# A change to a kernel

A Trainium2 kernel in Tile for eight cores. Each change is traced through the code before it is run; then its result is given, and at the end why.

## The inputs

From the reference program:

~~~python
kernel_name = 'mk_adj_preln_d4_adj_r2_d4028e'
~~~

The reference program's inputs, by name, type and shape, before any split over the cores:

~~~text
x: bfloat16 [3327, 256]
adj: bfloat16 [3327, 3327]
L0_gnn_W: bfloat16 [256, 256]
L0_gnn_a: bfloat16 [512, 1]
L0_gnn_wtrans: bfloat16 [512, 256]
L1_gnn_W: bfloat16 [256, 256]
L1_gnn_b: bfloat16 [256]
L2_gnn_weight: bfloat16 [256, 256]
L3_gnn_t: bfloat16 [1]
L3_gnn_weight: bfloat16 [256, 256]
~~~

## The kernel

This version passes the check below.

~~~python
from contextlib import ExitStack
from concourse import bass, mybir
from concourse.masks import make_identity
ALU = mybir.AluOpType
ACT = mybir.ActivationFunctionType
AX = mybir.AxisListType
BF = mybir.dt.bfloat16
F32 = mybir.dt.float32
I32 = mybir.dt.int32
N = 3327
D = 256
OWN = 416
NT = 4
SZ = [112, 112, 96, 96]
OFF = [0, 112, 224, 320]
KN = [7, 7, 6, 6]
K0 = [0, 7, 14, 20]
NK = 26
TAIL = 12
SH = 2
RING = 6
PW = 416 + SH
EPS = 1e-5
GROUPS = [list(range(8))]
def input_shard_spec():
    return {}
def kernel(tc, ins, outs):
    nc = tc.nc
    x, adj, out = ins["x"], ins["adj"], outs[0]
    with (
        tc.sbuf_pool(name="sb", bufs=1) as sb,
        tc.sbuf_pool(name="wk", bufs=2) as wk,
        tc.psum_pool(name="ps", bufs=1) as ps,
    ):
        def acc_tile(t, shape, dt, nm):
            return ps.tile(shape, dt, name=nm, tag=f"acc{t}")
        def z_tile(shape, dt, nm):
            return ps.tile(shape, dt, name=nm, tag="z", bufs=2)
        def m_tile(shape, dt, nm):
            return ps.tile(shape, dt, name=nm, tag="m", bufs=2)
        def load_rows(eng, pid, dst, src, f, t, between=None, body_=True, tail_=True):
            body = bass.AP(src, 0, [[NK * f, 128], [f, NK - 1], [1, f]])
            kn = KN[t] - (t == 3)
            rows = body[bass.ds(pid * 16, 16), K0[t]:K0[t] + kn, :].rearrange("p a f -> a p f")
            if body_:
                eng.dma_start(out=dst[0:16 * kn, t, 0:f], in_=rows)
            if t == 3 and tail_:
                tail = bass.AP(src, (NK - 1) * f, [[NK * f, 127], [1, f]])
                last = (pid * OWN + (OWN - 1)) % N
                eng.dma_start(out=dst[80:95, t, 0:f], in_=tail[bass.ds(pid * 16, 15), :])
                if between is not None:
                    between()
                eng.dma_start(out=dst[95:96, t, 0:f], in_=src[bass.ds(last, 1), :])
        front = ExitStack()
        front.enter_context(tc.manual_schedule())
        class Exchange:
            def __init__(self, dst, w):
                self.dst, self.w = dst, w
                self.es = ExitStack()
                self.cc = self.es.enter_context(tc.collective(replica_groups=GROUPS, shared_outs=[dst[:]], sems=NT))
                self.inc = [0] * NT
            def view(self, t):
                return self.dst[:, K0[t]:K0[t] + KN[t], 0:self.w]
            def send(self, t, src):
                self.inc[t] = self.cc.remote_dma_broadcast_einops(
                    self.view(t), src[:SZ[t], 0:self.w], remote_sem=self.cc.sems[t],
                    repeat="R (a p) f -> S (R p) a f", sizes={"p": 16})
            def wait(self, t):
                self.cc.wait_inc(self.cc.sems[t], self.inc[t], acquire=[self.view(t)])
            def close(self):
                self.es.close()
        W0 = sb.tile([128, 2, D], BF, name="W0")
        abc = sb.tile([128, 2, D], BF, name="abc")
        xin = sb.tile([128, NT, D], BF, name="xin")
        A = sb.tile([128, NT, 3328], BF, name="A")
        idf = sb.tile([128, 128], F32, name="idf")
        idb = sb.tile([128, 128], BF, name="idb")
        epst = sb.tile([128, 1], F32, name="epst")
        m1t = sb.tile([128, 1], F32, name="m1t")
        onesW = sb.tile([128, 34], BF, name="onesW")
        onesA, onesR = onesW[:, 2:34], onesW[:, 0:32]
        U2B = sb.tile([128, NK, 32], BF, name="U2B")
        c128 = sb.tile([128, 128], BF, name="c128")
        sel = sb.tile([128, 3], F32, name="sel")
        mv = sb.tile([128, NT, 2], F32, name="mv")
        wh1 = sb.tile([128, NT], F32, name="wh1")
        T = sb.tile([128, NK, OWN], BF, name="T")
        PM = sb.tile([128, 2 * NK + RING, PW], BF, name="PM")
        MP, MM = PM[:, 0:NK], PM[:, NK:2 * NK]
        PX = sb.tile([128, NK + RING, OWN], BF, name="PX")
        rxA = sb.tile([128, NK, D + 2], BF, name="rxA")
        rxB = sb.tile([128, NK, D], BF, name="rxB")
        hM = sb.tile([128, NK, D], BF, name="hM")
        warm = hM[:, 0:2, :].rearrange("p k f -> p (k f)")
        nc.vector.memset(warm, 0.0)
        nc.gpsimd.memset(A[:, 0, N:N + 1], 0.0)
        nc.vector.memset(A[64:128, 3, N:N + 1], 0.0)
        nc.scalar.dma_start(out=W0[:], in_=ins["L0_gnn_W"][:, :].rearrange("(b p) f -> p b f", p=128))
        nc.scalar.dma_start(out=abc[:], in_=ins["L0_gnn_a"][:, :].rearrange("(w f) o -> (o w) f", w=2).partition_broadcast(128))
        nc.scalar.preload_act_table_set("natural_log_exp_and_others")
        pid_s = nc.sync.partition_id()
        pid_a = nc.scalar.partition_id()
        pid_g = nc.gpsimd.partition_id()
        load_rows(nc.sync, pid_s, xin, x, D, 0)
        load_rows(nc.sync, pid_s, A, adj, N, 0)
        load_rows(nc.gpsimd, pid_g, xin, x, D, 1)
        make_identity(nc, idf[:])
        load_rows(nc.scalar, pid_a, xin, x, D, 2)
        load_rows(nc.scalar, pid_a, xin, x, D, 3)
        ex = Exchange(rxA, D + 2)
        def keep_warm(n, src, w):
            for _ in range(n):
                nc.tensor.matmul(w[:], lhsT=src[:, 0:128], rhs=src, start=True, stop=True)
        hot = acc_tile(3, [128, 416], F32, "warmup")
        keep_warm(7, warm[:, 0:416], hot)
        nc.vector.memset(c128[:], 1.0 / 128)
        nc.vector.memset(epst[:], EPS)
        nc.vector.memset(m1t[:], -1.0)
        nc.vector.memset(onesW[:], 0.0)
        nc.vector.memset(onesW[:, 2:3], 1.0)
        nc.vector.memset(mv[:], 1.0)
        nc.gpsimd.memset(wh1[:], 0.0)
        nc.gpsimd.memset(U2B[:], 0.0)
        nc.gpsimd.memset(MP[:, :, 0:1], 1.0)
        nc.gpsimd.memset(A[:, 1:3, N:N + 1], 0.0)
        for t in (1, 2):
            load_rows(nc.sync, pid_s, A, adj, N, t)
        load_rows(nc.sync, pid_s, A, adj, N, 3, body_=False)
        nc.gpsimd.memset(MP[:, :, 1:2], 0.0)
        nc.gpsimd.affine_select(out=MP[:, NK - 1, 0:1], in_=MP[:, NK - 1, 0:1], compare_op=ALU.is_ge, fill=0.0, base=126, pattern=[[0, 1]], channel_multiplier=-1)
        def cols(t):
            return slice(SH + OFF[t], SH + OFF[t] + SZ[t])
        trs = {}
        def transposes(t, tj, tag):
            s = SZ[t]
            At = A[:s, t, :].rearrange("i (P k) -> i k P", k=NK)
            alloc = {"z": z_tile, "m": m_tile}.get(tag) or (lambda *a: acc_tile(tag, *a))
            pt = alloc([128, KN[tj], s], BF, f"tr{t}_{tj}")
            for a in range(KN[tj]):
                nc.tensor.matmul(pt[:, a, :], lhsT=At[:, K0[tj] + a, :], rhs=idb[:s, :s], is_transpose=True, start=True, stop=True)
            trs[t, tj] = pt
        def evac(t, tj, act=False):
            dst = T[:, K0[tj]:K0[tj] + KN[tj], OFF[t]:OFF[t] + SZ[t]]
            if act:
                nc.scalar.copy(dst, trs[t, tj][:])
            else:
                nc.vector.tensor_copy(dst, trs[t, tj][:])
        def mask(t, tj, eng=None):
            ks = slice(K0[tj], K0[tj] + KN[tj])
            (eng or nc.vector).tensor_scalar(out=MP[:, ks, cols(t)], in0=T[:, ks, OFF[t]:OFF[t] + SZ[t]], scalar1=0.0, scalar2=None, op0=ALU.is_gt)
        def strip_sum(pd, c, first, final, ones, src):
            nc.tensor.matmul(pd[32 * c:32 * c + 32, :], lhsT=ones, rhs=src, start=first, stop=final, tile_position=(0, 32 * c), skip_group_check=True)
        def stat(t):
            st = wk.tile([128, 6], F32, name="st")
            nc.vector.bn_stats(out=st[:SZ[t]], in_=xin[:SZ[t], t, :])
            nc.vector.bn_aggr(out=mv[:SZ[t], t, :], in_=st[:SZ[t]])
        lnv = sb.tile([128, NT], F32, name="lnv")
        rstd = sb.tile([128, NT], F32, name="rstd")
        nmr = sb.tile([128, NT], F32, name="nmr")
        mine0 = sb.tile([128, NT, D + 2], BF, name="mine0")
        own2 = sb.tile([128, NT], F32, name="own2")
        wab = sb.tile([128, 2, D], F32, name="wab")
        def inv_std(p):
            nc.scalar.activation(out=lnv[:, p], in_=mv[:, p, 1], func=ACT.Ln, bias=epst[:])
            nc.scalar.activation(out=rstd[:, p], in_=lnv[:, p], func=ACT.Exp, scale=-0.5)
        def shift(p):
            nc.vector.scalar_tensor_tensor(out=nmr[:, p], in0=mv[:, p, 0], scalar=-1.0, in1=rstd[:, p], op0=ALU.mult, op1=ALU.mult)
        def h0(t):
            s = SZ[t]
            nc.scalar.activation(out=mine0[:s, t, 0:D], in_=xin[:s, t, :], func=ACT.Relu, scale=rstd[:s, t:t + 1], bias=nmr[:s, t:t + 1])
        def dot(t, w, out):
            s = SZ[t]
            junk = wk.tile([128, D], F32, name="junk")
            nc.vector.tensor_tensor_reduce(out=junk[:s], in0=mine0[:s, t, 0:D], in1=wab[:s, w, :], scale=1.0, scalar=0.0, op0=ALU.mult, op1=ALU.add, accum_out=out[:s, t:t + 1])
        def split(p, s):
            hi, lo = mine0[:s, p, D], mine0[:s, p, D + 1]
            nc.vector.tensor_copy(hi, own2[:s, p])
            nc.vector.tensor_tensor(out=lo, in0=own2[:s, p], in1=hi, op=ALU.subtract)
        LO, HI = slice(0, 2), slice(2, 4)
        nc.vector.tensor_copy(idb[:], idf[:])
        W0T = wk.tile([128, 2, D], BF, name="W0T", tag="junk")
        acb = wk.tile([128, 4, 128], BF, name="acb", tag="junk")
        pt0 = m_tile([128, 2, D], BF, "pt0")
        for ob in range(2):
            for ib in range(2):
                nc.tensor.matmul(pt0[:, ob, ib * 128:(ib + 1) * 128], lhsT=W0[:, ib, ob * 128:(ob + 1) * 128], rhs=idb[:], is_transpose=True, start=True, stop=True)
        pa = m_tile([128, 4, 128], F32, "pa")
        for w in range(2):
            for b in range(2):
                nc.tensor.matmul(pa[:, 2 * w + b, :], lhsT=abc[:, w, b * 128:(b + 1) * 128], rhs=c128[:], start=True, stop=True)
        keep_warm(3, warm[:, 0:416], hot)
        nc.vector.tensor_copy(W0T[:], pt0[:])
        nc.scalar.copy(acb[:], pa[:])
        pws = {}
        for w in (1, 0):
            pws[w] = m_tile([128, D], F32, "pw")
            for b in range(2):
                nc.tensor.matmul(pws[w][:], lhsT=acb[:, 2 * w + b, :], rhs=W0T[:, b, :], start=(b == 0), stop=(b == 1))
        pcw = z_tile([128, 2, 2], F32, "pcw")
        for ib in range(2):
            for w in range(2):
                for b in range(2):
                    nc.tensor.matmul(pcw[:, ib, w:w + 1], lhsT=W0T[:, b, ib * 128:(ib + 1) * 128], rhs=acb[:, 2 * w + b, 0:1], start=(b == 0), stop=(b == 1))
        wacb = sb.tile([128, 2, 2], BF, name="wacb")
        def norms():
            for w in range(2):
                for b in range(2):
                    wcol = wacb[:, b, w:w + 1]
                    nc.tensor.matmul(pn[:, w:w + 1], lhsT=wcol.to_broadcast([128, 128]), rhs=wcol, start=(w == 0 and b == 0), stop=(b == 1), skip_group_check=True)
        pn = z_tile([128, 2], F32, "pn")
        nrm = sb.tile([128, 2], F32, name="nrm")
        lim = sb.tile([128, 1], F32, name="lim")
        fast = sb.tile([128, 1], F32, name="fast")
        sc = sb.tile([128, 1], F32, name="sc")
        fl = sb.tile([1, 1], I32, name="fl")
        xr = sb.tile([128, NT, D], F32, name="xr")
        Wt = sb.tile([128, 4, D], BF, name="Wt")
        w1bc = sb.tile([128, OWN], F32, name="w1bc")
        rho = sb.tile([128, OWN], BF, name="rho")
        def own_scores(t):
            s = SZ[t]
            nc.tensor.matmul(pb[:, OFF[t]:OFF[t] + s], lhsT=wh1[:s, t:t + 1].to_broadcast([s, 128]), rhs=idf[:s, :s], start=True, stop=True)
        stat(0), stat(1)
        inv_std(LO)
        nc.scalar.copy(wab[:, 1, :], pws[1][:])
        shift(LO)
        nc.vector.tensor_copy(wacb[:], pcw[:])
        keep_warm(2, warm[:, 0:416], hot)
        norms()
        for tj in range(4):
            transposes(0, tj, tj)
        h0(0)
        nc.scalar.copy(wab[:, 0, :], pws[0][:])
        h0(1)
        stat(2)
        stat(3)
        dot(0, 1, own2)
        dot(1, 1, own2)
        inv_std(HI)
        shift(HI)
        split(slice(0, 1), 112)
        h0(2), h0(3)
        ex.send(0, mine0[:, 0])
        nc.gpsimd.memset(A[0:64, 3, N:N + 1], 0.0)
        load_rows(nc.sync, pid_s, A, adj, N, 3, tail_=False)
        evac(0, 0, True)
        transposes(1, 0, "z")
        evac(1, 0, True)
        transposes(1, 1, "z")
        dot(0, 0, wh1)
        dot(1, 0, wh1)
        pb = m_tile([128, OWN], F32, "pb")
        own_scores(0)
        own_scores(1)
        nc.vector.tensor_copy(nrm[:], pn[:])
        nc.vector.scalar_tensor_tensor(out=lim[:], in0=nrm[:, 0:1], scalar=0.64, in1=nrm[:, 1:2], op0=ALU.mult, op1=ALU.add)
        nc.vector.tensor_scalar(out=fast[:], in0=lim[:], scalar1=9.4, scalar2=None, op0=ALU.is_le)
        dot(2, 0, wh1)
        nc.vector.tensor_scalar(out=fl[:], in0=fast[0:1], scalar1=0.5, scalar2=None, op0=ALU.is_lt)
        nc.vector.tensor_scalar(out=sc[:], in0=fast[:], scalar1=-0.2, scalar2=None, op0=ALU.mult)
        dot(3, 0, wh1)
        own_scores(2)
        own_scores(3)
        dot(2, 1, own2)
        dot(3, 1, own2)
        split(slice(1, 2), 112)
        split(HI, 96)
        mask(0, 0, nc.gpsimd)
        ex.send(1, mine0[:, 1])
        ex.send(2, mine0[:, 2])
        ex.send(3, mine0[:, 3])
        nc.gpsimd.memset(Wt[:, 0, 0:2], 0.0)
        evac(0, 1, True)
        transposes(2, 0, 0)
        nc.scalar.activation(out=rho[:], in_=pb[:], func=ACT.Exp, scale=0.8)
        nc.scalar.copy(w1bc[:], pb[:])
        evac(0, 2, True)
        evac(0, 3, True)
        mask(1, 0)
        evac(2, 0)
        mask(2, 0)
        transposes(2, 1, "z")
        nc.vector.tensor_reduce(out=sel[:], in_=idf[:].rearrange("p (c m) -> p m c", m=32)[:, 0:3, :], axis=AX.X, op=ALU.add)
        mask(0, 1)
        for t in range(NT):
            ex.wait(t)
        ex.close()
        flag = nc.values_load(fl[0:1, 0:1], min_val=0, max_val=1)
        with tc.If(flag > 0):
            Ef = rxB[:].rearrange("p k f -> p (k f)").bitcast(F32)
            Xf = hM[:].rearrange("p k f -> p (k f)").bitcast(F32)
            X = Xf.rearrange("p (P k) -> p P k", k=NK)
            E3 = Ef.rearrange("p (k P) -> p k P", k=NK)
            wh2s = sb.tile([128, NK], F32, name="wh2s")
            ext = sb.tile([128, 2, NT], F32, name="ext")
            top = sb.tile([128, 2, NT], F32, name="top")
            nc.vector.tensor_tensor(out=wh2s[:], in0=rxA[:, :, D], in1=rxA[:, :, D + 1], op=ALU.add)
            nc.vector.tensor_tensor(out=E3, in0=idf[:].unsqueeze(1).to_broadcast([128, NK, 128]), in1=wh2s[:].unsqueeze(2).to_broadcast([128, NK, 128]), op=ALU.mult)
            for k in range(0, NK, 4):
                n = min(4, NK - k)
                pz = acc_tile(k // 4 % 2, [128, 4, 128], F32, "pz")
                nc.tensor.matmul(pz[:, 0:n, :].rearrange("p k P -> p (k P)"), lhsT=m1t[:].to_broadcast([128, 128]), rhs=Ef[:, 128 * k:128 * (k + n)], start=True, stop=True)
                nc.scalar.activation(out=X[:, :, k:k + n].rearrange("p P k -> p k P"), in_=pz[:, 0:n, :], func=ACT.Copy, scale=-1.0)
            nc.vector.memset(ext[:], 0.0)
            for t in range(NT):
                s = SZ[t]
                for w in range(2):
                    nc.vector.tensor_scalar(out=Ef[:s], in0=A[:s, t, :], scalar1=0.0, scalar2=1.0, op0=ALU.is_gt, op1=ALU.subtract)
                    nc.vector.scalar_tensor_tensor(out=Ef[:s], in0=Ef[:s], scalar=1e30, in1=Xf[:s], op0=ALU.mult, op1=(ALU.add, ALU.subtract)[w])
                    nc.vector.tensor_reduce(out=ext[:s, w, t:t + 1], in_=Ef[:s], axis=AX.X, op=ALU.max)
            for w in range(2):
                nc.vector.tensor_tensor(out=ext[:, w], in0=wh1[:], in1=ext[:, w], op=(ALU.add, ALU.subtract)[w])
                nc.vector.scalar_tensor_tensor(out=top[:, w], in0=ext[:, w], scalar=0.2, in1=ext[:, w], op0=ALU.mult, op1=ALU.max)
            pts = []
            for w in range(2):
                pt = acc_tile(2 + w, [128, OWN], F32, "pt")
                for t in range(NT):
                    s = SZ[t]
                    nc.tensor.matmul(pt[:, OFF[t]:OFF[t] + s], lhsT=top[:s, w, t:t + 1].to_broadcast([s, 128]), rhs=idf[:s, :s], start=True, stop=True)
                pts.append(pt)
            for k in range(0, NK, 8):
                n = min(8, NK - k)
                full = [128, n, OWN]
                Eg = Ef[:, 0:n * OWN].rearrange("p (k i) -> p k i", i=OWN)
                Xg = Xf[:, 0:n * OWN].rearrange("p (k i) -> p k i", i=OWN)
                nc.vector.tensor_tensor(out=Eg, in0=w1bc[:].unsqueeze(1).to_broadcast(full), in1=wh2s[:, k:k + n].unsqueeze(2).to_broadcast(full), op=ALU.add)
                nc.vector.scalar_tensor_tensor(out=Eg, in0=Eg, scalar=0.2, in1=Eg, op0=ALU.mult, op1=ALU.max)
                for w, dst in ((0, PX[:, k:k + n, :]), (1, MM[:, k:k + n, SH:])):
                    nc.vector.tensor_tensor(out=Xg, in0=Eg, in1=pts[w][:].unsqueeze(1).to_broadcast(full), op=ALU.subtract)
                    nc.vector.tensor_scalar(out=Xg, in0=Xg, scalar1=(1.0, -1.0)[w], scalar2=0.0, op0=ALU.mult, op1=ALU.min)
                    nc.scalar.activation(out=dst, in_=Xg, func=ACT.Exp)
        nc.sync.dma_start(out=Wt[:], in_=ins["L0_gnn_wtrans"][:, :].rearrange("(b p) f -> p b f", p=128))
        W1 = sb.tile([128, 2, D], BF, name="W1")
        nc.sync.dma_start(out=W1[:], in_=ins["L1_gnn_W"][:, :].rearrange("(b p) f -> p b f", p=128))
        W2r = sb.tile([128, 2, D], BF, name="W2r")
        nc.sync.dma_start(out=W2r[:], in_=ins["L2_gnn_weight"][:, :].rearrange("(b p) f -> p b f", p=128))
        W3 = sb.tile([128, 2, D], BF, name="W3")
        nc.sync.dma_start(out=W3[:], in_=ins["L3_gnn_weight"][:, :].rearrange("(b p) f -> p b f", p=128))
        b1 = sb.tile([128, D], BF, name="b1")
        nc.sync.dma_start(out=b1[:], in_=ins["L1_gnn_b"][:].unsqueeze(0).partition_broadcast(128))
        tsb = sb.tile([128, 1], BF, name="tsb")
        nc.sync.dma_start(out=tsb[:], in_=ins["L3_gnn_t"][:].unsqueeze(0).partition_broadcast(128))
        def spread(pd):
            ds = [wk.tile([128, 224], F32, name=f"ds{h}", bufs=1) for h in range(2)]
            nc.vector.tensor_copy(ds[0][:], pd[:, 0:224])
            nc.scalar.copy(ds[1][:, 0:192], pd[:, 224:OWN])
            return ds
        def to_columns(ds):
            pr = m_tile([128, NT, 3], F32, "pr")
            for t in range(NT):
                o = OFF[t] % 224
                nc.tensor.matmul(pr[:SZ[t], t, :], lhsT=ds[t // 2][:, o:o + SZ[t]], rhs=sel[:], start=True, stop=True)
            return pr
        def collect(pr, res):
            nc.vector.tensor_copy(res[:112, 0:2, :], pr[:112, 0:2, :])
            nc.vector.tensor_copy(res[:96, 2:4, :], pr[:96, 2:4, :])
        dsum = sb.tile([128, NT, 3], F32, name="dsum")
        dis = sb.tile([128, NT], F32, name="dis")
        lnd = sb.tile([128, NT], F32, name="lnd")
        neg = sb.tile([128, NT], F32, name="neg")
        rec = sb.tile([128, NT, 2], F32, name="rec")
        emp = sb.tile([128, NT], F32, name="emp")
        sg2 = sb.tile([128, 2, D], BF, name="sg2")
        W2 = sb.tile([128, 2, D], BF, name="W2")
        Wd = sb.tile([128, 2, D], BF, name="Wd")
        ts = sb.tile([128, 1], F32, name="ts")
        omt = sb.tile([128, 1], F32, name="omt")
        own1 = sb.tile([128, 16], F32, name="own1")
        cb = sb.tile([128, D], BF, name="cb")
        nc.gpsimd.memset(dsum[:], 1.0)
        accs = [acc_tile(t, [128, 4, SZ[t] + (SH if t == 0 else 0)], F32, f"y{t}") for t in range(NT)]
        Y0 = [SH, 0, 0, 0]
        def att(k, t):
            s = SZ[t]
            for sg, P, h in ((0, MP, rxA), (1, MM, hM)):
                lo = 0 if (t == 0 and sg == 0) else Y0[t]
                for b in range(2):
                    nc.tensor.matmul(accs[t][:, 2 * sg + b, lo:Y0[t] + s], lhsT=h[:, k, b * 128:(b + 1) * 128], rhs=P[:, k, SH + OFF[t] - Y0[t] + lo:SH + OFF[t] + s], start=(k == 0 and b == 0 and sg == 0), stop=(k == NK - 1), skip_group_check=True)
        wh2 = sb.tile([128, NK], F32, name="wh2")
        nw2 = sb.tile([128, NK], F32, name="nw2")
        v1 = sb.tile([128, NK], F32, name="v1")
        v2 = sb.tile([128, NK], F32, name="v2")
        u2 = sb.tile([128, NK], F32, name="u2")
        def factors(ks):
            nc.vector.tensor_tensor(out=wh2[:, ks], in0=rxA[:, ks, D], in1=rxA[:, ks, D + 1], op=ALU.add)
            nc.vector.tensor_scalar(out=nw2[:, ks], in0=wh2[:, ks], scalar1=-0.8, scalar2=None, op0=ALU.mult)
            nc.scalar.activation(out=u2[:, ks], in_=wh2[:, ks], func=ACT.Exp, scale=sc[:])
            nc.scalar.activation(out=v1[:, ks], in_=wh2[:, ks], func=ACT.Exp)
            nc.scalar.activation(out=v2[:, ks], in_=wh2[:, ks], func=ACT.Exp, scale=0.2)
        def sum_weights(ks):
            nc.gpsimd.tensor_copy(U2B[:, ks, 1], u2[:, ks])
        def scores(k0):
            for k in (k0, k0 + 1):
                nc.scalar.activation(out=PM[:, 2 * NK + k % RING, SH:], in_=w1bc[:], func=ACT.Exp, scale=-0.8, bias=nw2[:, k:k + 1])
        def scaled(k0):
            for k in (k0, k0 + 1):
                if k % 3 == 2 and k > 6:
                    nc.scalar.activation(out=hM[:, k, :], in_=rxA[:, k, 0:D], func=ACT.Copy, scale=u2[:, k:k + 1])
                else:
                    nc.gpsimd.tensor_scalar(out=hM[:, k, :], in0=rxA[:, k, 0:D], scalar1=u2[:, k:k + 1], scalar2=None, op0=ALU.mult)
        def positive(k):
            nc.vector.tensor_scalar(out=PX[:, NK + k % RING, :], in0=rho[:], scalar1=v1[:, k:k + 1], scalar2=v2[:, k:k + 1], op0=ALU.mult, op1=ALU.max)
        def row_sums(k0):
            for d in range(2):
                strip_sum(pdd, d, False, k0 == NK - 2, onesA, MP[:, k0 + d, SH:])
            for d in range(2):
                strip_sum(pdd, 2 + d, False, k0 == NK - 2, U2B[:, k0 + d, :], MM[:, k0 + d, SH:])
        def degrees(ks, lo=0, hi=OWN):
            for k in ks:
                strip_sum(pdd[:, lo:hi], k % 4, k < 4 and lo == 0, False, onesR, T[:, k, lo:hi])
        pdd = m_tile([128, OWN], F32, "pdd")
        keep_warm(10, T[:, 0, 0:D], pdd[:, 0:D])
        degrees(range(7), 0, OFF[3])
        transposes(3, 0, "m")
        late = {4: ((2, 1), (3, 1)), 10: ((3, 2),), 14: ((2, 3),), 16: ((3, 3),)}
        pool = {0: (1, 1), 6: (1, 2), 8: (2, 2), 12: (1, 3)}
        back = {0: ((1, 1), (2, 1)), 2: ((3, 1),), 4: ((1, 2),), 6: ((2, 2),), 8: ((3, 2),), 10: ((1, 3),), 12: ((2, 3),), 14: ((3, 3),)}
        forth = {0: ((1, 2),), 2: ((2, 2),), 4: ((3, 2),), 6: ((1, 3),), 8: ((2, 3),), 10: ((3, 3),)}
        sums = {2: (0, 2), 10: (4, 6, 8, 10), 16: (12, 14, 16), 22: (18, 20, 22)}
        def negative(k, n, lo=0, hi=OWN):
            slot = k % RING
            nc.vector.tensor_tensor(out=MM[:, k:k + n, SH + lo:SH + hi], in0=PM[:, bass.ds(flag * (k - NK - slot) + (2 * NK + slot), n), SH + lo:SH + hi], in1=MP[:, k:k + n, SH + lo:SH + hi], op=ALU.min)
        def masked(k, n, lo=0, hi=OWN):
            slot = k % RING
            nc.vector.tensor_tensor(out=MP[:, k:k + n, SH + lo:SH + hi], in0=PX[:, bass.ds(flag * (k - NK - slot) + (NK + slot), n), lo:hi], in1=MP[:, k:k + n, SH + lo:SH + hi], op=ALU.mult)
        factors(slice(0, 7))
        mask(0, 2)
        mask(0, 3)
        scores(0)
        positive(0), positive(1)
        scaled(0)
        sum_weights(slice(0, 7))
        evac(3, 0, True)
        for k0 in range(0, NK, 2):
            if k0 == 0:
                for k in (0, 1):
                    negative(k, 1, 0, OFF[3])
                    masked(k, 1, 0, OFF[3])
                    for t in range(3):
                        att(k, t)
                mask(3, 0)
                negative(0, 2, OFF[3])
                masked(0, 2, OFF[3])
            else:
                negative(k0, 2)
            if k0 == 2:
                masked(k0, 2)
            if k0 + 2 < NK:
                scores(k0 + 2)
                scaled(k0 + 2)
                positive(k0 + 2), positive(k0 + 3)
            if k0 > 2:
                masked(k0, 2)
            if k0 == 2:
                factors(slice(7, NK))
                sum_weights(slice(7, NK))
            for t, tj in late.get(k0, ()):
                mask(t, tj)
            for p in back.get(k0, ()):
                evac(*p, True)
            if k0 in pool:
                mask(*pool[k0], nc.gpsimd)
            if k0 == NK - 2:
                row_sums(k0)
                ds = spread(pdd)
                for t in range(2):
                    att(k0, t), att(k0 + 1, t)
                continue
            for k in (k0, k0 + 1):
                for t in (3,) if k0 == 0 else range(NT if k0 < NK - TAIL else 2):
                    att(k, t)
            if k0 == 0:
                degrees(range(7), OFF[3], OWN)
                transposes(3, 1, "m")
            for k in sums.get(k0, ()):
                row_sums(k)
            for p in forth.get(k0, ()):
                transposes(*p, "z")
            if k0 == 10:
                degrees(range(7, 19))
            if k0 == 16:
                degrees(range(19, NK))
            if k0 == 22:
                nc.scalar.mul(Wt[:, 2:4, :], Wt[:, 2:4, :], -1.0)
                nc.scalar.activation(out=sg2[:], in_=W2r[:], func=ACT.Sign)
        nc.gpsimd.tensor_tensor(out=Wd[:], in0=Wt[:, 0:2, :], in1=Wt[:, 2:4, :], op=ALU.add)
        def less1(t):
            nc.gpsimd.tensor_scalar(out=xr[:SZ[t], t, :], in0=xin[:SZ[t], t, :], scalar1=1.0, scalar2=None, op0=ALU.subtract)
        less1(0)
        less1(1)
        def stats(t):
            s = SZ[t]
            st = wk.tile([128, 6], F32, name="st")
            nc.vector.bn_stats(out=st[:s], in_=xr[:s, t, :])
            nc.vector.bn_aggr(out=mv[:s, t, :], in_=st[:s])
        def inv_norm(t, bias):
            s = SZ[t]
            lv = wk.tile([128, 2], F32, name="lv", bufs=4)
            nc.scalar.activation(out=lv[:s, 0:1], in_=mv[:s, t, 1:2], func=ACT.Ln, bias=epst[:s])
            kw = {} if bias is None else {"bias": bias}
            nc.scalar.activation(out=lv[:s, 1:2], in_=lv[:s, 0:1], func=ACT.Exp, scale=-0.5, **kw)
            return lv[:s, 1:2]
        def centre(t, eng):
            s = SZ[t]
            q = wk.tile([128, D], F32, name="q")
            eng.tensor_scalar(out=q[:s], in0=xr[:s, t, :], scalar1=mv[:s, t, 0:1], scalar2=0.0, op0=ALU.subtract, op1=ALU.max)
            return q
        def scale_to(t, q, r, dst):
            nc.vector.tensor_scalar(out=dst, in0=q[:SZ[t]], scalar1=r, scalar2=None, op0=ALU.mult)
        def outgoing(nm):
            return wk.tile([128, D], BF, name=nm, tag="mine", bufs=8)
        class Layer:
            def __init__(self, nm, rx, adjT=T, apart=False):
                self.adjT, self.apart = adjT, apart
                self.ac = []
                for t in range(NT):
                    a = acc_tile(t, [128, 2, 112], F32, f"{nm}{t}")
                    b = m_tile([128, 112], F32, f"{nm}{t}b") if apart and t == 3 else a[:, 1]
                    self.ac.append((a[:, 0], b, a))
                self.rx, self.seen, self.yt = rx, set(), {}
            def passes(self, tj, *tiles, halves=((0, 1),), part=slice(None)):
                for ti in tiles:
                    s = SZ[ti]
                    for bs in halves:
                        for k in range(K0[tj], K0[tj] + KN[tj])[part]:
                            for b in bs:
                                bank = ti, b if self.ac[ti][1].tensor is not self.ac[ti][0].tensor else 0
                                nc.tensor.matmul(self.ac[ti][b][:, :s], lhsT=self.rx[:, k, b * 128:(b + 1) * 128], rhs=self.adjT[:, k, OFF[ti]:OFF[ti] + s], start=(bank not in self.seen), stop=(k == NK - 1), skip_group_check=True)
                                self.seen.add(bank)
            def take(self, t):
                s = SZ[t]
                if self.apart and t == 3:
                    ya = wk.tile([128, 112], BF, name="ya")
                    yb = wk.tile([128, 112], BF, name="yb")
                    nc.scalar.copy(ya[:, :s], self.ac[t][0][:, :s])
                    nc.vector.tensor_copy(yb[:, :s], self.ac[t][1][:, :s])
                    self.yt[t] = ya, yb
                else:
                    yt = wk.tile([128, 4, 112], BF, name="yt")
                    nc.scalar.copy(yt[:, 0:2, :s], self.ac[t][2][:, :, :s])
                    self.yt[t] = yt[:, 0], yt[:, 1]
            def project(self, t, W):
                s = SZ[t]
                z = z_tile([128, D], F32, "z")
                for b in range(2):
                    nc.tensor.matmul(z[:s, :], lhsT=self.yt[t][b][:, :s], rhs=W[:, b, :], start=(b == 0), stop=(b == 1))
                return z
        zs, yts, us, ezs, lvs, dgs, sts, qs = {}, {}, {}, {}, {}, {}, {}, {}
        def tail0(t, ks):
            for k in ks:
                att(k, t)
        def take0(t):
            s, y0 = SZ[t], Y0[t]
            yt = wk.tile([128, 4, 112], BF, name="yt")
            if t == 0:
                nc.scalar.copy(yt[:, 2:4, :s], accs[t][:, 2:4, y0:y0 + s])
                nc.vector.tensor_copy(yt[:, 0:2, :s], accs[t][:, 0:2, y0:y0 + s])
            else:
                nc.scalar.copy(yt[:, :, :s], accs[t][:, :, y0:y0 + s])
            yts[t] = yt
        def project0(t):
            s, yt = SZ[t], yts[t]
            z = z_tile([128, 2, D], F32, "z0")
            for sg in (1, 0):
                for b in range(2):
                    nc.tensor.matmul(z[:s, sg, :], lhsT=yt[:, 2 * sg + b, :s], rhs=Wt[:, 2 * sg + b, :], start=(b == 0 and sg == 1), stop=(b == 1 and sg == 1), skip_group_check=True)
            zs[t] = z
        def add_mean(t):
            s = SZ[t]
            nc.tensor.matmul(zs[t][:s, 0, :], lhsT=dgs[t][:s, :s], rhs=cb[:s, :], start=False, stop=True, skip_group_check=True)
        def shift0(t):
            s = SZ[t]
            u = wk.tile([128, D], F32, name="u", tag="u")
            nc.scalar.activation(out=u[:s], in_=zs[t][:s, 0, :], func=ACT.Identity, scale=rec[:s, t, 0:1], bias=1.0)
            us[t] = u
        def weigh0(t):
            s = SZ[t]
            nc.vector.scalar_tensor_tensor(out=us[t][:s], in0=zs[t][:s, 1, :], scalar=rec[:s, t, 1:2], in1=us[t][:s], op0=ALU.mult, op1=ALU.add)
        def exp0(t):
            s = SZ[t]
            ez = wk.tile([128, D], F32, name="ez")
            nc.scalar.activation(out=ez[:s], in_=us[t][:s], func=ACT.Exp, bias=m1t[:s])
            ezs[t] = ez
        def elu0(t):
            s, u = SZ[t], us[t]
            nc.vector.scalar_tensor_tensor(out=u[:s], in0=ezs[t][:s], scalar=1.0, in1=u[:s], op0=ALU.min, op1=ALU.max)
        def add0(t):
            s, u = SZ[t], us[t]
            nc.vector.tensor_tensor(out=xr[:s, t, :], in0=u[:s], in1=xr[:s, t, :], op=ALU.add)
        def bn0(t):
            sts[t] = wk.tile([128, 6], F32, name="st")
            nc.vector.bn_stats(out=sts[t][:SZ[t]], in_=xr[:SZ[t], t, :])
        def aggr0(t):
            s = SZ[t]
            nc.vector.bn_aggr(out=mv[:s, t, :], in_=sts[t][:s])
        def inv0(t):
            s = SZ[t]
            lvs[t] = inv_norm(t, lnd[:s, t:t + 1])
        def centre0(t):
            qs[t] = centre(t, nc.vector)
        def final0(t):
            m = outgoing("mine1")
            if t == 1:
                nc.scalar.activation(out=m[:SZ[t], :], in_=qs[t][:SZ[t]], func=ACT.Copy, scale=lvs[t])
            else:
                scale_to(t, qs[t], lvs[t], m[:SZ[t], :])
            ex.send(t, m)
        ex = Exchange(rxB, D)
        hm = wk.tile([128, 2], BF, name="hm")
        nc.vector.tensor_scalar(out=hm[:], in0=accs[0][:, 0:2, 0], scalar1=1.0 / N, scalar2=None, op0=ALU.mult)
        tail = [range(k, k + 4) for k in range(NK - TAIL, NK, 4)]
        take0(0)
        prd = to_columns(ds)
        pc = m_tile([128, D], F32, "pc")
        for b in range(2):
            nc.tensor.matmul(pc[:], lhsT=hm[:, b:b + 1].to_broadcast([128, 128]), rhs=Wd[:, b, :], start=(b == 0), stop=(b == 1))
        nc.scalar.copy(cb[:], pc[:])
        project0(0)
        tail0(2, tail[0][:2])
        collect(prd, dsum)
        nc.vector.tensor_scalar(out=emp[:], in0=dsum[:, :, 0], scalar1=0.0, scalar2=None, op0=ALU.is_equal)
        nc.vector.scalar_tensor_tensor(out=rec[:], in0=dsum[:, :, 0:2], scalar=0.0, in1=dsum[:, :, 0:2], op0=ALU.is_equal, op1=ALU.add)
        for t in range(NT):
            s = SZ[t]
            dgs[t] = wk.tile([128, 112], BF, name="dg", bufs=4)
            (nc.gpsimd if t else nc.vector).tensor_scalar(out=dgs[t][:s, :s], in0=idb[:s, :s], scalar1=emp[:s, t:t + 1], scalar2=None, op0=ALU.mult)
        less1(2)
        less1(3)
        nc.gpsimd.tensor_copy(ts[:], tsb[:])
        nc.gpsimd.tensor_scalar(out=omt[:], in0=ts[:], scalar1=-1.0, scalar2=1.0, op0=ALU.mult, op1=ALU.add)
        nc.gpsimd.tensor_scalar(out=own1[:], in0=idf[:, bass.ds(pid_g * 16, 16)], scalar1=omt[:], scalar2=None, op0=ALU.mult)
        nc.vector.reciprocal(rec[:], rec[:])
        take0(1)
        add_mean(0)
        tail0(2, tail[0][2:])
        tail0(2, tail[1])
        project0(1)
        shift0(0)
        nc.vector.tensor_scalar(out=lnd[:], in0=dsum[:, :, 2], scalar1=1e-30, scalar2=None, op0=ALU.max)
        nc.vector.tensor_scalar(out=neg[:], in0=dsum[:, :, 2], scalar1=0.0, scalar2=-1e30, op0=ALU.is_le, op1=ALU.mult)
        weigh0(0)
        add_mean(1)
        tail0(2, tail[2])
        exp0(0)
        shift0(1)
        nc.scalar.activation(out=lnd[:], in_=lnd[:], func=ACT.Ln)
        elu0(0)
        add0(0)
        bn0(0)
        aggr0(0)
        weigh0(1)
        nc.vector.scalar_tensor_tensor(out=lnd[:], in0=lnd[:], scalar=-0.5, in1=neg[:], op0=ALU.mult, op1=ALU.add)
        take0(2)
        tail0(3, tail[0])
        tail0(3, tail[1])
        inv0(0)
        exp0(1)
        centre0(0)
        final0(0)
        elu0(1)
        add0(1)
        project0(2)
        add_mean(2)
        tail0(3, tail[2])
        shift0(2)
        weigh0(2)
        take0(3)
        exp0(2)
        bn0(1)
        aggr0(1)
        inv0(1)
        elu0(2)
        centre0(1)
        add0(2)
        pw2 = m_tile([128, 2, D], BF, "pw2")
        for ob in range(2):
            for db in range(2):
                nc.tensor.matmul(pw2[:, db, ob * 128:(ob + 1) * 128], lhsT=sg2[:, ob, db * 128:(db + 1) * 128], rhs=idb[:], is_transpose=True, start=True, stop=True)
        project0(3)
        add_mean(3)
        shift0(3)
        final0(1)
        bn0(2)
        aggr0(2)
        inv0(2)
        weigh0(3)
        centre0(2)
        exp0(3)
        ex.wait(0)
        a1 = Layer("a1", rxB)
        a1.passes(0, 0)
        final0(2)
        elu0(3)
        add0(3)
        bn0(3)
        aggr0(3)
        inv0(3)
        centre0(3)
        final0(3)
        nc.scalar.activation(out=dis[:], in_=lnd[:], func=ACT.Exp)
        nc.scalar.copy(W2[:], pw2[:])
        for t in range(1, NT):
            ex.wait(t)
        ex.close()
        ex1 = Exchange(rxA, D)
        def finish1(t):
            s = SZ[t]
            z = a1.project(t, W1)
            zz = wk.tile([128, D], F32, name="zz", tag="u")
            nc.vector.scalar_tensor_tensor(out=zz[:s], in0=z[:s], scalar=dis[:s, t:t + 1], in1=b1[:s], op0=ALU.mult, op1=ALU.add)
            total = wk.tile([128, 1], F32, name="total")
            nc.vector.scalar_tensor_tensor(out=xr[:s, t, :], in0=zz[:s], scalar=0.0, in1=xr[:s, t, :], op0=ALU.max, op1=ALU.add, accum_out=total[:s])
            m = outgoing("mine2")
            nc.vector.tensor_scalar(out=m[:s, :], in0=xr[:s, t, :], scalar1=float(D), scalar2=total[:s], op0=ALU.mult, op1=ALU.is_gt)
            ex1.send(t, m)
        a1.passes(0, 1, 2, 3)
        a1.passes(1, 0, 1, 2)
        a1.passes(2, 0, 1)
        a1.passes(1, 3, part=slice(0, 2))
        a1.passes(3, 0)
        a1.take(0)
        a1.passes(3, 1)
        finish1(0)
        a1.take(1)
        a1.passes(2, 2)
        finish1(1)
        a1.passes(1, 3, part=slice(2, 7))
        a1.passes(3, 2)
        a1.take(2)
        a1.passes(2, 3)
        finish1(2)
        a1.passes(3, 3)
        a1.take(3)
        ex1.wait(0)
        a2 = Layer("a2", rxA)
        a2.passes(0, 0)
        finish1(3)
        for t in range(1, NT):
            ex1.wait(t)
        ex1.close()
        ex2 = Exchange(rxB, D)
        TI = PX[:, 0:NK]
        for t in range(NT):
            ks = slice(K0[t], K0[t] + KN[t])
            nc.vector.tensor_scalar(out=TI[:, ks, :], in0=T[:, ks, :], scalar1=ts[:], scalar2=None, op0=ALU.mult)
        diag = bass.AP(PX.tensor, TI.offset, [list(TI.ap[0]), [OWN + 16, NK], [1, 16]])
        nc.vector.tensor_tensor(out=diag, in0=diag, in1=own1[:].unsqueeze(1).to_broadcast([128, NK, 16]), op=ALU.add)
        def finish2(t):
            s = SZ[t]
            z = a2.project(t, W2)
            nc.vector.scalar_tensor_tensor(out=xr[:s, t, :], in0=z[:s], scalar=0.0, in1=xr[:s, t, :], op0=ALU.max, op1=ALU.add)
            stats(t)
        def send2(t):
            m = outgoing("mine3")
            r = inv_norm(t, None)
            scale_to(t, centre(t, nc.vector), r, m[:SZ[t], :])
            ex2.send(t, m)
        a2.passes(0, 1)
        a2.passes(1, 0, 1)
        a2.passes(2, 0, 1)
        a2.passes(0, 2)
        a2.passes(3, 0)
        a2.take(0)
        a2.passes(3, 1)
        finish2(0)
        a2.take(1)
        send2(0)
        a2.passes(1, 2)
        finish2(1)
        a2.passes(2, 2)
        a2.passes(3, 2)
        a2.take(2)
        send2(1)
        a2.passes(0, 3)
        finish2(2)
        a2.passes(1, 3)
        a2.passes(2, 3)
        a2.passes(3, 3)
        a2.take(3)
        send2(2)
        ex2.wait(0)
        a3 = Layer("a3", rxB, TI, True)
        a3.passes(0, 0)
        finish2(3)
        send2(3)
        for t in range(1, NT):
            ex2.wait(t)
        ex2.close()
        ex3 = Exchange(rxA, D)
        def finish3(t):
            s = SZ[t]
            z = a3.project(t, W3)
            m = outgoing("mine4")
            nc.vector.tensor_tensor(out=m[:s, :], in0=z[:s], in1=xr[:s, t, :], op=ALU.add)
            ex3.send(t, m)
        a3.passes(1, 0)
        a3.passes(0, 1)
        a3.passes(1, 1)
        a3.passes(2, 0, 1)
        a3.passes(3, 0)
        a3.take(0)
        a3.passes(3, 1)
        finish3(0)
        a3.take(1)
        a3.passes(0, 2)
        finish3(1)
        for tj in range(1, 4):
            a3.passes(tj, 2)
        a3.take(2)
        a3.passes(0, 3)
        finish3(2)
        for b in range(2):
            for tj in range(1, 4):
                a3.passes(tj, 3, halves=((b,),))
        a3.take(3)
        finish3(3)
        for t in range(NT):
            ex3.wait(t)
        ex3.close()
        body = bass.AP(out, 0, [[NK * D, 128], [D, NK - 1], [1, D]])
        for t in range(NT):
            kn = KN[t] - (t == 3)
            (nc.gpsimd if t == 2 else nc.sync).dma_start(out=body[:, K0[t]:K0[t] + kn, :], in_=rxA[:, K0[t]:K0[t] + kn, 0:D])
        tail = bass.AP(out, (NK - 1) * D, [[NK * D, 127], [1, D]])
        nc.sync.dma_start(out=tail, in_=rxA[:127, NK - 1, 0:D])
        front.close()
~~~

## The check

Each version is built for the chip and then run in the instruction-level simulator with its race detector on. The run must end, and the outputs must be finite and agree with the reference within bounds. A version can fail by a data race, a semaphore race, a deadlock, NaN or inf, wrong values, a read of memory that it has not written, or a refusal by the build. The simulator fills memory that was never written with NaN and refuses most reads of bytes that still belong to an earlier tile. Tile gives a tile its slot at its first write; tiles of one tag take their slots in the order in which the code first writes them, while other ready work may be reordered; a deadlock over slots is found when the kernel is built.

## Change 1, to the kernel above

~~~diff
--- before.py
+++ after.py
@@ -271,17 +271,11 @@
         ex.send(3, mine0[:, 3])
         nc.gpsimd.memset(Wt[:, 0, 0:2], 0.0)
         evac(0, 1, True)
-        transposes(2, 0, 0)
+        transposes(2, 0, "z")
         nc.scalar.activation(out=rho[:], in_=pb[:], func=ACT.Exp, scale=0.8)
         nc.scalar.copy(w1bc[:], pb[:])
         evac(0, 2, True)
-        evac(0, 3, True)
         mask(1, 0)
-        evac(2, 0)
-        mask(2, 0)
-        transposes(2, 1, "z")
-        nc.vector.tensor_reduce(out=sel[:], in_=idf[:].rearrange("p (c m) -> p m c", m=32)[:, 0:3, :], axis=AX.X, op=ALU.add)
-        mask(0, 1)
         for t in range(NT):
             ex.wait(t)
         ex.close()
@@ -409,10 +403,14 @@
             for k in ks:
                 strip_sum(pdd[:, lo:hi], k % 4, k < 4 and lo == 0, False, onesR, T[:, k, lo:hi])
         pdd = m_tile([128, OWN], F32, "pdd")
-        keep_warm(10, T[:, 0, 0:D], pdd[:, 0:D])
+        factors(slice(0, 7))
+        evac(2, 0)
+        mask(2, 0)
+        keep_warm(6, rxA[:, 0, 0:D], pdd[:, 0:D])
+        transposes(2, 1, "z")
         degrees(range(7), 0, OFF[3])
         transposes(3, 0, "m")
-        late = {4: ((2, 1), (3, 1)), 10: ((3, 2),), 14: ((2, 3),), 16: ((3, 3),)}
+        late = {0: ((0, 1),), 4: ((2, 1), (3, 1)), 10: ((3, 2),), 12: ((0, 2),), 14: ((2, 3),), 16: ((3, 3),), 18: ((0, 3),)}
         pool = {0: (1, 1), 6: (1, 2), 8: (2, 2), 12: (1, 3)}
         back = {0: ((1, 1), (2, 1)), 2: ((3, 1),), 4: ((1, 2),), 6: ((2, 2),), 8: ((3, 2),), 10: ((1, 3),), 12: ((2, 3),), 14: ((3, 3),)}
         forth = {0: ((1, 2),), 2: ((2, 2),), 4: ((3, 2),), 6: ((1, 3),), 8: ((2, 3),), 10: ((3, 3),)}
@@ -423,13 +421,12 @@
         def masked(k, n, lo=0, hi=OWN):
             slot = k % RING
             nc.vector.tensor_tensor(out=MP[:, k:k + n, SH + lo:SH + hi], in0=PX[:, bass.ds(flag * (k - NK - slot) + (NK + slot), n), lo:hi], in1=MP[:, k:k + n, SH + lo:SH + hi], op=ALU.mult)
-        factors(slice(0, 7))
-        mask(0, 2)
-        mask(0, 3)
         scores(0)
         positive(0), positive(1)
         scaled(0)
+        nc.vector.tensor_reduce(out=sel[:], in_=idf[:].rearrange("p (c m) -> p m c", m=32)[:, 0:3, :], axis=AX.X, op=ALU.add)
         sum_weights(slice(0, 7))
+        evac(0, 3, True)
         evac(3, 0, True)
         for k0 in range(0, NK, 2):
             if k0 == 0:
~~~

### Trace

1. The hunks:
- Before the waits: `transposes(2, 0, 0)` becomes `transposes(2, 0, "z")`, moving tr2_0 from tag acc0 to z (two slots). Removed here: `evac(0, 3, True)`, `evac(2, 0)`, `mask(2, 0)`, `transposes(2, 1, "z")`, the `sel` reduction, `mask(0, 1)`.
- After `pdd`: `factors(slice(0, 7))`, `evac(2, 0)`, `mask(2, 0)`, six warm-up matmuls on `rxA` instead of ten on `T`, then `transposes(2, 1, "z")`.
- `late` gains (0,1) at 0, (0,2) at 12, (0,3) at 18.
- Before the loop: `factors`, `mask(0, 2)`, `mask(0, 3)` go; `sel` and `evac(0, 3, True)` arrive.

2. Are the later masks in time? `negative(k0, 2)` reads `MP[:, k0:k0+2]`. tj=1 covers k=7..13, first read at k0=6; its tile-0 mask is issued at k0=0. tj=2 covers 14..19, first read at k0=14; mask at 12. tj=3 covers 20..25, first read at k0=20; mask at 18. `row_sums` reads k=12,14,16 and their successors at k0=16, after `masked(16, 2)`. At each trip `late` runs after that trip's `masked`, on k not yet touched. Closed.

3. Are `T` bytes present for their new readers? `mask(0, 1)` needs `evac(0, 1, True)`, still before the waits. `mask(0, 2)` needs `evac(0, 2, True)`, also there. `mask(0, 3)` at k0=18 needs `evac(0, 3, True)`, now before the loop. `degrees(range(7), 0, OFF[3])` reads tiles 0..2 of k 0..6; `evac(2, 0)` precedes it. `degrees(range(19, NK))` at k0=16 follows all tj=3 evacuations (`back` ends at 14). Closed.

4. The new warm-up: `rhs=rxA[:, 0, 0:D]` is bf16 that `ex.wait(0)` acquired, and `lhsT` is its first 128 columns. Output is 256 fp32, inside one bank. `degrees` then starts each 32-partition strip with `first` for k<4, over columns 0..319, which covers the warm-up's 256. Those values are discarded by the starts. Closed.

5. `sel` is first read in `to_columns`, after the main loop. `factors` still precedes `scores(0)` and `scaled(0)`. Both close.

6. Slots of z: pcw and pn take two. tr1_0 follows pcw, which `wacb` has read. tr1_1 can take tr1_0's slot, since `evac(1, 0, True)` stands before it. pn is released by `tensor_copy(nrm[:], pn[:])`, before tr2_0 is written. tr1_1 and tr2_0 are then both live across the If, which allocates no z tile. tr2_1 waits for tr2_0, released by `evac(2, 0)` just before. At k0=0 `evac(1,1)` and `evac(2,1)` precede `transposes(1, 2, "z")`. No cycle in z.

7. Slots of the acc tags, with `bufs=1`: `transposes(0, tj, tj)` puts tr0_0..tr0_3 in acc0..acc3. At the If, acc0, acc1 and acc2 have been evacuated by `evac(0, 0..2, True)`, and tr2_0 no longer holds acc0. tr0_3 still holds acc3, because its only reader, `evac(0, 3, True)`, now stands after the If.

8. Does anything between need acc3? Inside `tc.If(flag > 0)`: `pt = acc_tile(2 + w, [128, OWN], F32, "pt")` for w=0 and 1. With w=1 this is tag acc3, first written by the `own_scores`-like matmul with `lhsT=top[:s, w, t:t + 1]`. It needs the single acc3 slot, which is released only after `evac(0, 3, True)` on ScalarE. That copy is written after the whole If, and ScalarE itself runs instructions inside the If (`activation(out=dst, in_=Xg, func=ACT.Exp)`), which read `Xg` computed from `pts[w]`. So PE waits for the copy; ScalarE cannot reach the copy until its Exp has run; Exp waits for `pts[1]`.

9. Could the copy be hoisted ahead of the If? It depends only on tr0_3 and would be ready, but the code sits under `tc.manual_schedule()`, entered by `front` and closed at the end, which by its name keeps the written order. An If is also scheduled as one unit, so nothing outside slips into it. How strictly manual mode holds the order is not printed; that is the one doubt. That the flag may be 0 at run time does not help: slots are settled when the kernel is built.

10. Later acc3 user y3: first written by `att(k, 3)` in the loop, after `evac(0, 3, True)`; that one is fine.

11. Weighed: masks, `T`, `sel`, z and `pdd` all close. The one fault is the acc3 slot: tr0_3 outlives the If that must write pt in the same slot. The forecast is a slot deadlock found at the build, before any value is computed.

Verdict before the run: it deadlocks (chance of passing: 12 in 100).

### Result

The version deadlocked.

~~~text
concourse.bass_interp.DeadlockException: Deadlock detected!
Tile pt_436 (needed by I-375, BassTileConditionalBlock from kernel.py::283) is waiting for a slot of tag 'acc3' of pool 'ps' (bufs=1); all of that tag's slots are held by tr0_3_265.
If the tiles on a line above must be live at the same time, raise bufs= for their tag or give some of them another tag.
Core 0, ins I-473, InstDMACopy from kernel.py::326 deadlocked waiting for instruction I-375, BassTileConditionalBlock from kernel.py::283 to start in instruction I-473
Core 0, ins I-475, InstDMACopy from kernel.py::328 deadlocked waiting for instruction I-473, InstDMACopy from kernel.py::326 to start in instruction I-475
Core 0, ins I-477, InstDMACopy from kernel.py::330 deadlocked waiting for instruction I-475, InstDMACopy from kernel.py::328 to start in instruction I-477
Core 0, ins I-479, InstDMACopy from kernel.py::332 deadlocked waiting for instruction I-477, InstDMACopy from kernel.py::330 to start in instruction I-479
Core 0, ins I-481, InstDMACopy from kernel.py::334 deadlocked waiting for instruction I-479, InstDMACopy from kernel.py::332 to start in instruction I-481
Core 0, ins I-483, InstDMACopy from kernel.py::336 deadlocked waiting for instruction I-481, InstDMACopy from kernel.py::334 to start in instruction I-483
Core 0, ins I-497, InstMemset from kernel.py::364 deadlocked waiting for instruction I-375, BassTileConditionalBlock from kernel.py::283 to start in instruction I-497
Core 0, ins I-508, InstTensorTensor from kernel.py::379 deadlocked waiting for instruction I-375, BassTileConditionalBlock from kernel.py::283 to start in instruction I-508
Core 0, ins I-509, InstTensorScalarPtr from kernel.py::380 deadlocked waiting for instruction I-508, InstTensorTensor from kernel.py::379 to complete in instruction I-509
Core 0, ins I-510, InstActivation from kernel.py::381 deadlocked waiting for instruction I-508, 
~~~

## Trying a fix

Step 8 found it: pt_436 is its `pt` with w=1, tr0_3_265 its tr0_3, I-375 its If; the later lines queue behind I-375. The second `pt` needs another slot: acc1, which the last `pz` leaves, lets `evac(0, 3, True)` stay behind the waits.

~~~diff
--- before.py
+++ after.py
@@ -308,5 +308,5 @@
             pts = []
             for w in range(2):
-                pt = acc_tile(2 + w, [128, OWN], F32, "pt")
+                pt = acc_tile(2 - w, [128, OWN], F32, "pt")
                 for t in range(NT):
                     s = SZ[t]
~~~

The If then writes only acc0, acc1 and acc2, whose tr0_0, tr0_1 and tr0_2 are evacuated before it. The seven `pz` tiles alternate over acc0 and acc1, each read by its Copy before `pt` follows. Its 416 fp32 columns fit one bank. tr0_3 keeps acc3 until its copy, ahead of y3. The risk left is a fault behind the deadlock in the moved masks, where none is seen. Chance of passing: 88 in 100.

The patched version passed the check.

The run confirms that the deadlock is cured for the check, with the whole change kept; the patched version was not run on a chip. In the text before the patch, acc1 "which the last `pz` leaves" is false: the last, k=24, is in acc0, and acc1's last is k=20. The slot is free in time all the same, since `top`, which the matmuls into `pt` read, depends on all seven `pz` reads. Whether the If's arm ran is not shown.

## Why change 1 failed

A one-slot tag must lose its holder before the next tile of that tag is written, and a conditional block is scheduled as one unit, so each slot that it needs from outside must be free before the block starts. The message names the block as what needs acc3 for `pt` and `tr0_3` as the tile that holds it. Before the change, the last copy out of acc3, `evac(0, 3, True)`, stood ahead of the block; the change put it after the block.

On a chip. The build stops while the instructions are being ordered, so no program exists and nothing reaches a chip.

On a chip. The build stops while the instructions are being ordered, so no program exists and nothing reaches a chip.

The trace in hindsight. The forecast was right. Steps 7 and 8 decided it.

In step 8 the cycle through `Exp` and `pts[1]` is more than the build needs: the message has the whole conditional block waiting for the slot before it starts. Step 9's doubt, that "How strictly manual mode holds the order is not printed", is settled for this case: the copy was not brought forward. Its remark that a flag of 0 at run time does not help is borne out. Steps 2 to 6 closed the moved masks, `sel`, z and `pdd`; the patched version leaves all of those lines as they are and passes.

To carry over. When a change moves the last read of a tile past a conditional block, list every tile first written inside that block, working out computed tags such as `2 + w`, and check that the tiles still held when the block starts leave each of those tags the slots that the block needs.
